# A change to a kernel

A Trainium2 kernel in raw Bass. Each change is traced through the code before it is run; then its result is given, and at the end why.

## The inputs

From the reference program:

~~~python
kernel_name = 'mk_lm_tower_d4_tok_ids256_r4_b9722d'
~~~

The reference program's inputs, by name, type and shape:

~~~text
x: int32 [4, 512]
mask_BSS_b0_1: bool [4, 512, 512]
fside_BSS_rel_dist: float32 [4, 512, 512]
L0_tok_atom_embed: float32 [100, 64]
L0_tok_neighbor_embed: float32 [100, 64]
L0_tok_w_rd: float32 [64]
L0_tok_w1: float32 [128, 64]
L0_tok_b1: float32 [64]
L0_tok_gamma: float32 [64]
L0_tok_beta: float32 [64]
L0_tok_w2: float32 [64, 64]
L0_tok_b2: float32 [64]
L0_attn_Wks: float32 [8, 64, 32]
L0_attn_Wqs: float32 [8, 64, 32]
L0_attn_Wvs: float32 [8, 64, 64]
L0_attn_Wo: float32 [8, 64, 64]
L0_ffn_gate_w: float32 [64, 16]
L0_ffn_gate_b: float32 [16]
L0_ffn_w1: float32 [16, 64, 128]
L0_ffn_b1: float32 [16, 128]
L0_ffn_w2: float32 [16, 128, 64]
L0_ffn_b2: float32 [16, 64]
L0_ffn_gamma: float32 [64]
L0_ffn_beta: float32 [64]
L1_attn_Wq: float32 [64, 64]
L1_attn_Wk: float32 [64, 64]
L1_attn_Wv: float32 [64, 64]
L1_ffn_W_gat: float32 [64, 16]
L1_ffn_att_src: float32 [4, 4]
L1_ffn_att_dst: float32 [4, 4]
L1_ffn_b_gat: float32 [16]
L1_ffn_ln_gamma: float32 [16]
L1_ffn_ln_beta: float32 [16]
L1_ffn_W1: float32 [4, 64, 128]
L1_ffn_b1: float32 [4, 128]
L1_ffn_W2: float32 [4, 128, 64]
L1_ffn_b2: float32 [4, 64]
L1_ffn_edge_index: int32 [2, 262144]
L2_attn_W_qkv: float32 [192, 64]
L2_attn_b_qkv: float32 [192]
L2_attn_kln_w: float32 [16, 1, 4]
L2_attn_kln_b: float32 [16, 1, 4]
L2_attn_vln_w: float32 [16, 1, 4]
L2_attn_vln_b: float32 [16, 1, 4]
L2_attn_W_proj: float32 [64, 64]
L2_attn_b_proj: float32 [64]
L2_ffn_router_w: float32 [8, 64]
L2_ffn_w1: float32 [8, 64, 64]
L2_ffn_b1: float32 [8, 64]
L2_ffn_w2: float32 [8, 64, 64]
L2_ffn_b2: float32 [8, 64]
L3_attn_Q: float32 [8, 32, 64]
L3_attn_K: float32 [8, 32, 64]
L3_attn_VO: float32 [8, 64, 64]
L3_ffn_ln1_w: float32 [64]
L3_ffn_ln2_w: float32 [64]
L3_ffn_wq: float32 [64, 64]
L3_ffn_wk: float32 [32, 64]
L3_ffn_wv: float32 [32, 64]
L3_ffn_wo: float32 [64, 64]
L3_ffn_router_w: float32 [8, 64]
L3_ffn_w1: float32 [8, 170, 64]
L3_ffn_w2: float32 [8, 64, 170]
L3_ffn_w3: float32 [8, 170, 64]
~~~

## The kernel

This version passes the check below. Parts that the changes do not touch are left out, as marked.

~~~python
from contextlib import ExitStack, contextmanager, nullcontext
import numpy as np
import concourse.bass as bass
from concourse import mybir
F32 = mybir.dt.float32
BF16 = mybir.dt.bfloat16
I32 = mybir.dt.int32
F8 = mybir.dt.float8e5
U8 = mybir.dt.uint8
U32 = mybir.dt.uint32
ALU = mybir.AluOpType
ACT = mybir.ActivationFunctionType
AX = mybir.AxisListType
P = 128
B, S, D = 4, 512, 64
NT = B * S // P
TB = S // P
N = B * S
# ... lines 19 to 25 left out
        self.sem = ctx.enter_context(nc.semaphore(name))
# ... lines 27 to 33 left out
    def at(self, k):
        return self.i * self.per + (self.start + k) if self.per else self.start + k
def bc(ap, axis, n):
    shape = list(ap.shape)
    shape.insert(axis, n)
    return ap.unsqueeze(axis).to_broadcast(shape)
# ... lines 40 to 42 left out
    at = {}
    a = 0
    for n, w in CONSTS.items():
        at[n] = out[:, a:a + w]
# ... lines 47 to 77 left out
def _program(nc, T, out, ctx):
# ... lines 79 to 86 left out
    PS = ctx.enter_context(nc.psum_tensor("PS", [P, 8, 512], F32))
# ... lines 88 to 106 left out
    H = sb("H", [P, NT, D])
    X = sb("X", [P, NT, D])
    XT2 = sb("XT2", [P, N])
# ... lines 110 to 114 left out
    C, a = {}, 0
    for n, w in CONSTS.items():
        C[n] = Cc[:, a:a + w]
        a += w
    W = {}
    KEYS, EDGE = 2176, 6144
    late = sb("late", [P, KEYS + EDGE])
# ... lines 122 to 124 left out
    for group, a, end in ((last_weights, 0, KEYS), (late_weights, KEYS, KEYS + EDGE)):
        for n in group:
            rows, cols = T["w_" + n].shape
# ... lines 128 to 138 left out
    def transposed(src, dst, width=D):
# ... lines 140 to 151 left out
            def _(eng):
                pe, act, _, _ = tallies()
                for c in range(4):
                    eng.wait_ge(tensor_done.sem, pe.at(4 * c + 4))
                    nc.scalar.copy(dst[:, c * 512:(c + 1) * 512], PS[0:width, c, :]).then_inc(act.up(), 1)
    def normalised(src, dst, eps=LN_EPS, center=True, gamma=None, beta=None, turned=None, act_fn=None, eps_out=None):
# ... lines 158 to 183 left out
            def _(eng):
                _, act, dve, _ = tallies()
                eng.wait_ge(vector_done.sem, dve.at(3 + 3 * center))
                nc.scalar.activation(st[:, 3, :], st[:, 2, :], ACT.Sqrt).then_inc(act.up(), 1)
                if act_fn is not None:
                    eng.wait_ge(vector_done.sem, dve.at(n))
                    nc.scalar.activation(dst[:], dst[:], act_fn).then_inc(act.up(), 1)
        if turned is not None:
            transposed(dst, turned, turned.shape[0])
    def projected(srcs, width, dst, bias=None, add=None):
# ... lines 194 to 197 left out
            def _(eng):
                pe, _, _, _ = tallies()
                for t in range(NT):
                    o = PS[:, t // per_bank, (t % per_bank) * width:(t % per_bank + 1) * width]
                    for j, (s, w) in enumerate(srcs):
                        ins = nc.tensor.matmul(o, s[:, t * P:(t + 1) * P], w(t) if callable(w) else w, start=(j == 0), stop=(j == len(srcs) - 1))
                    ins.then_inc(pe.up(), 1)
# ... lines 205 to 220 left out
            def _(eng):
                _, _, dve, _ = tallies()
                nc.vector.tensor_tensor(dst[:], x[:], y[:], ALU.add).then_inc(dve.up(), 1)
    arena = sb("arena", [P, 16384])
    def part(at, shape, dt=F32, rows=P):
# ... lines 226 to 233 left out
    identh = sb("identh", [P, P], BF16)
    causalh = sb("causalh", [P, P], BF16)
# ... lines 236 to 268 left out
    heads_added = Signal(ctx, nc, "heads_added")
    last_added = Signal(ctx, nc, "last_heads_added")
    def softmax_attention(nh, G, batch, project, vo_src, vo_of, values, dst, scale, entered, ones=1.0, causal=False, rope=None, after=None, weights=None):
        hr = P // nh
        NPAIR = nh // 2
        NV = vo_src.shape[-1] // D
        steps = [(g, c) for g in range(G) for c in range(TB)]
        U = len(steps)
        PU = 2 if rope else 1
        ahead = TB + 1
# ... lines 279 to 308 left out
        base = {x: x.count for x in (vo_turned, vo_ready, xo_ready, proj_done, roped, qk_ready, rows_done, max_done, split_done, max_turned, max_ready, cols_done,
                                     exp_done, later_zeroed, mixed, ctx_ready, heads_out, norm_step, heads_normed, heads_added, last_added)}
        at = lambda signal, k: base[signal] + k + 1
# ... lines 312 to 334 left out
        with nc.Block() as block:
            @block.tensor
            def _(eng):
# ... lines 338 to 351 left out
                def proj(g):
# ... lines 353 to 360 left out
                def rows(s):
# ... lines 362 to 490 left out
                    nc.scalar.copy(MT[:, g % 2, :], PSh[:, bank(("T", g, 0)), 0:S]).then_inc(max_ready.sem, 1)
# ... lines 492 to 524 left out
            def _(eng):
# ... lines 526 to 529 left out
                v.tensor_scalar(VO[:, :, D:D + 1].rearrange("p a b -> p (a b)"), C["last"].to_broadcast([P, 4]), ones, None, ALU.mult).then_inc(vo_ready.sem, 1)
                eng.wait_ge(vo_turned.sem, at(vo_turned, 0))
                nv = max(NV // 2, 1)
# ... lines 533 to 633 left out
            def _(eng):
# ... lines 635 to 639 left out
                def outs(g):
                    for p in range(NPAIR):
                        n = g * NPAIR + p
                        eng.wait_ge(heads_normed.sem, at(heads_normed, n))
                        for j in range(2):
# ... lines 645 to 648 left out
                            nc.gpsimd.tensor_tensor(y, y, ON[:, n % 2, j, :].rearrange("p (c d) -> p c d", d=D), ALU.add).then_inc(heads_added.sem, 1)
                def values_out(b):
                    rows = slice(b * TB, (b + 1) * TB)
                    entered.normed(eng, b)
                    nc.gpsimd.tensor_copy(XO[:, rows], values[:, rows]).then_inc(xo_ready.sem, 1)
                    eng.wait_ge(xo_ready.sem, at(xo_ready, 2 * b + 2))
                    nc.gpsimd.memset(XO[:, rows, D - 1:D], 1.0).then_inc(xo_ready.sem, 1)
# ... lines 656 to 668 left out
                for s, (g, c) in enumerate(steps):
                    if rope and c == 2 and g + 2 < G:
                        turned_pairs(g + 2)
                    if c == 1 and g >= 1:
# ... lines 673 to 680 stand in the diff
                          (max_done, U * NPAIR), (split_done, 5 * G), (max_turned, G), (max_ready, G), (cols_done, U * NPAIR), (exp_done, U * NPAIR), (later_zeroed, U * NPAIR if causal else 0),
                          (mixed, G * NPAIR), (ctx_ready, G * NPAIR), (heads_out, G * NPAIR), (norm_step, G * NPAIR), (heads_normed, G * NPAIR),
                          (heads_added, 2 * (G - 1) * NPAIR), (last_added, 2 * NPAIR)):
# ... lines 684 to 688 left out
    turned = Signal(ctx, nc, "keys_turned")
    keys_ready = Signal(ctx, nc, "keys_ready")
    diag_done = Signal(ctx, nc, "diag_done")
    masked = Signal(ctx, nc, "masked")
# ... lines 693 to 699 stand in the diff
                best_of = drafted[:, 16 * r + 8 * k:16 * r + 8 * k + 8]
                if r or k:
                    eng.wait_ge(dblock.sem, 4 * r + 2 * k)
# ... lines 703 to 708 stand in the diff
            if g >= 1:
# ... lines 710 to 715 left out
        base = {x: x.count for x in (vo_turned, vo_ready, xo_ready, proj_done, elu_part, qk_ready, diag_done, masked, turned, keys_ready, state_done, state_ready,
                                     mixed, ctx_ready, heads_out, norm_step, heads_normed, heads_added, last_added)}
        at = lambda signal, k: base[signal] + k + 1
# ... lines 719 to 721 left out
        NV = vo_src.shape[-1] // D
# ... lines 723 to 731 left out
        with nc.Block() as block:
            @block.sync
            def _(eng):
                for n in LATE:
                    eng.dma_start(W[n][:], held(n)).then_inc(late_in.sem, 16)
            @block.tensor
            def _(eng):
# ... lines 739 to 744 left out
                def proj(g):
# ... lines 746 to 851 left out
            def _(eng):
# ... lines 853 to 855 left out
                v.tensor_copy(VO[:, :, D:D + 1].rearrange("p a b -> p (a b)"), C["last"].to_broadcast([P, 4])).then_inc(vo_ready.sem, 1)
# ... lines 857 to 863 left out
                def outs(g):
                    for p in range(2):
# ... lines 866 to 871 left out
                        v.tensor_scalar(oden[:], o[:, :, :, D], eps, None, ALU.add).then_inc(norm_step.sem, 1)
# ... lines 873 to 875 left out
                        if n >= 2:
                            eng.wait_ge(heads_added.sem, at(heads_added, 2 * (n - 2) + 1))
# ... lines 878 to 880 left out
                        if g == G - 1:
                            eng.wait_ge(heads_normed.sem, at(heads_normed, n))
                            eng.wait_ge(heads_added.sem, at(heads_added, 4 * G - 5))
# ... lines 884 to 890 left out
                for g in range(G):
                    for p in range(2):
# ... lines 893 to 903 stand in the diff
                nc.gpsimd.tensor_copy(XO[:], values[:]).then_inc(xo_ready.sem, 1)
                eng.wait_ge(xo_ready.sem, at(xo_ready, 0))
                nc.gpsimd.memset(XO[:, :, D - 1:D], 1.0).then_inc(xo_ready.sem, 1)
                for n in range(2 * G - 2):
                    eng.wait_ge(heads_normed.sem, at(heads_normed, n))
                    for j in range(2):
                        b = batch(n // 2, j)
                        if 2 * n + j >= 1:
# ... lines 912 to 917 stand in the diff
                          (heads_normed, 2 * G), (heads_added, 4 * G - 4), (last_added, 4)):
# ... lines 919 to 922 left out
            def _(eng):
                pe, _, _, _ = tallies()
                for n, (l, r) in enumerate(pairs):
                    ins = nc.tensor.matmul(PS[0:D, 0, n * D:(n + 1) * D], l, r, start=True, stop=True)
                ins.then_inc(pe.up(), 1)
            @block.scalar
            def _(eng):
                pe, act, _, _ = tallies()
                eng.wait_ge(tensor_done.sem, pe.at(1))
                nc.scalar.copy(dst[:, 0:len(pairs) * D], PS[0:D, 0, 0:len(pairs) * D]).then_inc(act.up(), 1)
    pickh = sb("pickh", [P, 16], BF16)
    b2h = sb("b2h", [48, 3, 3, D], BF16)
    b2rest = sb("b2rest", [48, 3, D])
    L16 = sb("L16", [P, NT, 16])
# ... lines 937 to 951 left out
    turned_done = Signal(ctx, nc, "turned_done")
    hidden_done = Signal(ctx, nc, "hidden_done")
    mixed_done = Signal(ctx, nc, "mixed_done")
# ... lines 955 to 961 stand in the diff
        h0, m0, k0, c0, a0 = hidden_done.count, mixed_done.count, gated_done.count, out_copied.count, out_added.count
        RU = 2 if w3 else 3
        RG = 2 if w3 else 3
# ... lines 965 to 970 left out
        with nullcontext(block) as block:
            if aside is not None:
                @block.gpsimd
                def _(eng):
                    eng.wait_ge(gates_copied.sem, entered["quarter_copied"] + 2)
                    eng.wait_ge(gates_cast.sem, entered["quarter_copied"] + 2)
                    aside(eng)
# ... lines 978 to 980 left out
                def _(eng):
                    for q in range(B - 1):
                        for i in range(len(after.norms)):
                            after.centre(eng, q, i)
                            after.apply(eng, q, i)
            if store:
                @block.sync
                def _(eng):
                    for b in range(B):
                        eng.wait_ge(out_added.sem, a0 + b + 1)
                        eng.dma_start(out[b].rearrange("(t p) d -> p t d", p=P), dst[:, b * TB:(b + 1) * TB, :]).then_inc(written.sem, 16)
                    eng.wait_ge(written.sem, 16 * B)
            @block.tensor
            def _(eng):
# ... lines 995 to 1005 left out
                def gates(n):
# ... lines 1007 to 1078 left out
            def _(eng):
                for n in range(U + LAG + 2):
                    if n < U:
                        eng.wait_ge(hidden_done.sem, h0 + n + 1)
                        if w3:
# ... lines 1084 to 1086 left out
                            nc.vector.tensor_tensor(HM[0:rows, n % 2, :], ha, PS[0:rows, w3_bank(n), :], ALU.mult).then_inc(mixed_done.sem, 1)
# ... lines 1088 to 1094 left out
                        nc.vector.tensor_tensor(HG[0:rows, n % 4, :], ha, PS[0:rows, gate_bank(n), :], ALU.mult).then_inc(gated_done.sem, 1)
                        if n == 1:
                            entered["last_gates_out"]()
                        if between is not None:
                            between(eng, n)
                    if LAG + 1 <= n < U + LAG + 1 and tiles[n - LAG - 1][1] == T - 1:
# ... lines 1101 to 1106 stand in the diff
                        if q < B - 1:
                            if k == 0:
                                eng.wait_ge(out_added.sem, a0 + q + 1)
                                after.sums(eng, q, 0)
# ... lines 1111 to 1168 left out
    def features(w, srcs_T, dst, scale=None, bias=None):
        rows = dst.shape[0]
        with stage(pe=4, act=4) as (block, tallies):
            @block.tensor
            def _(eng):
                pe, _, _, _ = tallies()
                for c in range(4):
                    terms = w(c) if callable(w) else [(w, srcs_T[:, c * S:(c + 1) * S])]
                    for j, (l, r) in enumerate(terms):
                        ins = nc.tensor.matmul(PS[0:rows, c, :], l, r, start=(j == 0), stop=(j == len(terms) - 1))
                    ins.then_inc(pe.up(), 1)
            @block.scalar
            def _(eng):
                pe, act, _, _ = tallies()
                for c in range(4):
                    eng.wait_ge(tensor_done.sem, pe.at(c + 1))
                    nc.scalar.activation(dst[:, c * S:(c + 1) * S], PS[0:rows, c, :], ACT.Identity,
                                         bias=0.0 if bias is None else bias, scale=1.0 if scale is None else scale).then_inc(act.up(), 1)
# ... lines 1187 to 1193 left out
    Y = sb("Y", [P, NT, D])
    R = sb("R", [P, NT, D])
    KVm = sb("KVm", [D, B, D])
    MV = sb("MV", [D, 8 * D])
    notident = sb("notident", [P, P])
    w = lambda n: W["w_" + n][:]
    row = lambda n: W["r_" + n][:]
    NF = XT
# ... lines 1202 to 1296 left out
                v.tensor_copy(causalh[:], C["causal"]).then_inc(made.sem, 1)
# ... lines 1298 to 1520 left out
    one_gate = lambda e: [(slice(0, P), picked(e, P))]
    norm_steps = [Signal(ctx, nc, "norm_steps_q%d" % q) for q in range(4)]
# ... lines 1523 to 1537 left out
    class Norm:
        def __init__(self, src, dst, eps=LN_EPS, center=True, gamma=None, beta=None, plus=None):
            self.src, self.dst, self.eps, self.center, self.gamma, self.beta, self.plus = src, dst, eps, center, gamma, beta, plus
            self.done = (5 if center else 3) + (gamma is not None) + (beta is not None)
            self.steps = self.done + (plus is not None)
    class Entering:
        def __init__(self, norms):
            self.norms = norms
        def opened(self):
            self.base = [x.count for x in norm_steps]
            self.begins, n = [], 0
            for m in self.norms:
# ... lines 1550 to 1555 stand in the diff
            self.t0, self.x0 = tiles_turned.count, turned_copied.count
        def begin(self, eng, q, i):
            if self.begins[i]:
                eng.wait_ge(norm_steps[q].sem, self.base[q] + self.begins[i])
            return self.norms[i], self.base[q] + self.begins[i], slice(q * TB, (q + 1) * TB)
        def sums(self, eng, q, i):
            m, n, tq = self.begin(eng, q, i)
            if not m.center:
                return
            nc.vector.reduce_sum(st[:, 0, tq], m.src[:, tq], axis=AX.X).then_inc(norm_steps[q].sem, 1)
            eng.wait_ge(norm_steps[q].sem, n + 1)
            nc.vector.tensor_scalar(st[:, 1, tq], st[:, 0, tq], -1.0 / D, None, ALU.mult).then_inc(norm_steps[q].sem, 1)
        def centre(self, eng, q, i):
            m, n, tq = self.begin(eng, q, i)
            x = m.src[:, tq]
            if m.center:
                x = tA[:, tq]
                eng.wait_ge(norm_steps[q].sem, n + 2)
                nc.gpsimd.tensor_tensor(x, m.src[:, tq], bc(st[:, 1, tq], 2, D), ALU.add).then_inc(norm_steps[q].sem, 1)
                n += 3
                eng.wait_ge(norm_steps[q].sem, n)
            nc.gpsimd.tensor_tensor(tB[:, tq], x, x, ALU.mult).then_inc(norm_steps[q].sem, 1)
        def root(self, eng, q, i):
            m, n, tq = self.begin(eng, q, i)
            n += 4 if m.center else 1
            eng.wait_ge(norm_steps[q].sem, n)
            nc.vector.reduce_sum(st[:, 2, tq], tB[:, tq], axis=AX.X).then_inc(norm_steps[q].sem, 1)
            eng.wait_ge(norm_steps[q].sem, n + 1)
            nc.vector.tensor_scalar(st[:, 2, tq], st[:, 2, tq], 1.0 / D, m.eps, ALU.mult, ALU.add).then_inc(norm_steps[q].sem, 1)
        def apply(self, eng, q, i):
# ... lines 1586 to 1588 left out
            eng.wait_ge(norm_steps[q].sem, n)
            v.tensor_tensor(st[:, 3, tq], st[:, 2, tq], C["power"], ALU.pow).then_inc(norm_steps[q].sem, 1)
            n += 1
            eng.wait_ge(norm_steps[q].sem, n)
            v.tensor_tensor(m.dst[:, tq], tA[:, tq] if m.center else m.src[:, tq], bc(st[:, 3, tq], 2, D), ALU.mult).then_inc(norm_steps[q].sem, 1)
            for by, op in ((m.gamma, ALU.mult), (m.beta, ALU.add)):
                if by is not None:
                    n += 1
                    eng.wait_ge(norm_steps[q].sem, n)
                    v.tensor_tensor(m.dst[:, tq], m.dst[:, tq], bc(by, 1, TB), op).then_inc(norm_steps[q].sem, 1)
            if m.plus is not None:
                eng.wait_ge(norm_steps[q].sem, n + 1)
                to, l, r = m.plus
# ... lines 1602 to 1607 stand in the diff
            self.normed(eng, q)
            x = self.norms[-1].dst
            for t in range(TB):
                for r in range(2):
                    ins = nc.tensor.matmul(PS[r * D:(r + 1) * D, a, t * P:(t + 1) * P], x[:, q * TB + t, :], ident, start=True, stop=True, skip_group_check=bool(r))
            ins.then_inc(tiles_turned.sem, 1)
# ... lines 1614 to 1621 stand in the diff
        gv, ga = [s.count for s in gate_steps], [s.count for s in gate_exps]
        p0, c0 = products_done.count, products_copied.count
# ... lines 1624 to 1636 stand in the diff
                    aside(eng)
            if late:
                @block.sync
                def _(eng):
                    eng.wait_ge(late_in.sem, 16 * len(LATE))
            @block.vector
            def _(eng):
                v = nc.vector
                def norm(m, i, q):
                    own, tq = norm_steps[q], quarter(q)
                    base = nv[q] + first[norms.index(m)]
                    root = na[q] + 2 * norms.index(m)
                    x = m.src[:, tq]
                    if i or base > nv[q]:
                        eng.wait_ge(own.sem, base + i)
# ... lines 1652 to 1656 left out
                    elif k == 2:
                        eng.wait_ge(norm_roots[q].sem, root + 1)
                        v.reduce_sum(st[:, 2, tq], tB[:, tq], axis=AX.X).then_inc(own.sem, 1)
                    elif k == 3:
                        eng.wait_ge(norm_roots[q].sem, root + 2)
                        v.reciprocal(st[:, 3, tq], st[:, 3, tq]).then_inc(own.sem, 1)
                    elif k == 4:
                        v.tensor_tensor(m.dst[:, tq], tA[:, tq] if m.center else x, bc(st[:, 3, tq], 2, D), ALU.mult).then_inc(own.sem, 1)
                    elif k == 5 and m.gamma is not None:
                        v.tensor_tensor(m.dst[:, tq], m.dst[:, tq], bc(m.gamma, 1, TB), ALU.mult).then_inc(own.sem, 1)
# ... lines 1667 to 1671 left out
                def projection(h):
                    eng.wait_ge(quarter_projected.sem, q0 + (2 * h + 2 if single else 4))
                    for j, (_, width, dst, bias) in enumerate(proj):
# ... lines 1675 to 1678 left out
                            v.tensor_copy(d, p).then_inc(projection_out.sem, 1)
                        else:
# ... lines 1681 to 1686 stand in the diff
                            n = max(i for i in range(len(norms)) if first[i] <= k - q)
                            norm(norms[n], k - q - first[n], q)
                if products is not None and products[2] is not None:
                    eng.wait_ge(products_copied.sem, c0 + 1)
                    d = products[1][:, 0:len(products[0]) * D]
                    v.tensor_scalar(d, d, products[2], None, ALU.mult).then_inc(weights_scaled.sem, 1)
# ... lines 1693 to 1699 left out
                E, eps = gates
# ... lines 1701 to 1785 left out
            def _(eng):
                if norms:
                    nc.scalar.activation(idle[:, 0:1], C["eps"][:, 0:1], ACT.Sqrt).then_inc(table_set.sem, 1)
# ... lines 1789 to 1801 left out
                            nc.scalar.activation(st[:, 3, tq], st[:, 2, tq], ACT.Sqrt, bias=C["eps"][:, 0:1] if m.eps == LN_EPS else C["eps"][:, 1:2], scale=1.0 / D).then_inc(norm_roots[q].sem, 1)
                if products is not None:
                    eng.wait_ge(products_done.sem, p0 + 1)
                    nc.scalar.copy(products[1][:, 0:len(products[0]) * D], PS[0:D, 7, 0:len(products[0]) * D]).then_inc(products_copied.sem, 1)
                if gates is not None:
                    nc.scalar.activation(idle[:, 1:2], C["eps"][:, 0:1], ACT.Exp).then_inc(table_set.sem, 1)
                if turned is not None:
                    for q in range(4):
                        eng.wait_ge(tiles_turned.sem, t0 + q + 1)
                        nc.scalar.copy(turned[:, q * S:(q + 1) * S], PS[0:rows, q, :]).then_inc(turned_copied.sem, 1)
                if gates is None:
                    return
                for h in range(2):
# ... lines 1815 to 1817 left out
                    if gates[1] is not None:
                        eng.wait_ge(gate_steps[h].sem, when[h]["rest"])
                        nc.scalar.activation(tB[:, a, 0:gates[0]], tB[:, a, 0:gates[0]], ACT.Exp).then_inc(gate_exps[h].sem, 1)
# ... lines 1821 to 1824 left out
                then["gates_out"] = gates_out
# ... lines 1826 to 1832 stand in the diff
                    ins.then_inc(tiles_turned.sem, 1)
                def project(q):
                    eng.wait_ge(turned_copied.sem, x0 + q + 1)
                    for t in range(q * TB, (q + 1) * TB):
                        for j, (w_, width, _, _) in enumerate(proj):
# ... lines 1838 to 1846 stand in the diff
                    for n, (l, r) in enumerate(products[0]):
                        ins = nc.tensor.matmul(PS[0:D, 7, n * D:(n + 1) * D], l, r, start=True, stop=True)
                    ins.then_inc(products_done.sem, 1)
                long = len(norms) > 1 and norms[0].plus is not None
                for k in range(1, ready):
# ... lines 1852 to 1860 stand in the diff
                if turned is not None:
                    eng.wait_ge(turned_copied.sem, x0 + 4)
                if proj:
                    eng.wait_ge(projection_out.sem, o0 + 2 * len(proj))
# ... lines 1865 to 1878 left out
        for q in range(4):
            norm_steps[q].count += NS
            norm_roots[q].count += 2 * len(norms)
        for h in range(2):
            gate_exps[h].count += 0 if gates is None else 1 + (gates[1] is not None)
        for signal, k in ((weights_scaled, len(scales) + (products is not None and products[2] is not None)), (products_done, int(products is not None)),
# ... lines 1885 to 1900 stand in the diff
        def project(g, k, j):
            return [(slice(r * D, (r + 1) * D), w("a1_w" + "qk"[j])[r * D:(r + 1) * D], XT2[r * D:(r + 1) * D, (2 * g + r) * S:(2 * g + r + 1) * S]) for r in range(2)]
        softmax_attention(2, B // 2, lambda g, j: 2 * g + j, project, w("a1_wv"), lambda g, p: 0, X, H, 1.0, entered, ones=float(D) ** 0.5)
    C4 = 4
    HV, SV = 16, 20
# ... lines 1906 to 1946 left out
    def vector_steps(steps, waits={}):
        with stage(dve=len(steps)) as (block, tallies):
            @block.vector
            def _(eng):
                _, _, dve, _ = tallies()
                for f in steps:
                    f(nc.vector).then_inc(dve.up(), 1)
                    eng.wait_ge(vector_done.sem, dve.at(dve.k))
# ... lines 1955 to 1961 left out
    def graph_nodes():
        h4 = lambda: R[:, :, 0:16].rearrange("p t (h e) -> p t h e", e=4)
        steps = []
# ... lines 1965 to 1976 left out
            def _(eng):
                pe, _, _, _ = tallies()
                nc.tensor.matmul(PS[:, 4, 0:16 * SV], OHd[:, 1, 0, :], spread[:, 0, 0].rearrange("p h v -> p (h v)"), start=True, stop=True, skip_group_check=True).then_inc(pe.up(), 1)
            @block.scalar
            def _(eng):
                _, act, _, _ = tallies()
                nc.scalar.activation(PS[:, 0:4, 0:16 * (HV + 4)], vals[:, 0, 0, 0:1].unsqueeze(1).to_broadcast([P, 4, 16 * (HV + 4)]), ACT.Copy).then_inc(act.up(), 1)
            @block.vector
            def _(eng):
                _, _, dve, _ = tallies()
                for f in steps:
                    f(nc.vector).then_inc(dve.up(), 1)
                    eng.wait_ge(vector_done.sem, dve.at(dve.k))
# ... lines 1990 to 1992 left out
            def _(eng):
                pe, _, _, _ = tallies()
                for k in range(3):
                    ins = nc.tensor.matmul(PS[:, 7, 0:HV], identh[:, P - 1:P].to_broadcast([P, P]), tabS[:, k, :, NT - 1], start=(k == 0), stop=(k == 2))
                ins.then_inc(pe.up(), 1)
                for b in range(2):
                    ins = nc.tensor.matmul(PS[b * D:(b + 1) * D, 5, 0:NT], bins[:], C["bins"][:, b * NT:(b + 1) * NT], start=True, stop=True, skip_group_check=bool(b))
                ins.then_inc(pe.up(), 1)
            @block.vector
            def _(eng):
                pe, _, dve, _ = tallies()
                eng.wait_ge(tensor_done.sem, pe.at(1))
                nc.vector.tensor_copy(lone[:], PS[:, 7, 0:HV]).then_inc(dve.up(), 1)
                eng.wait_ge(vector_done.sem, dve.at(1))
                nc.vector.tensor_tensor(hatt[:, 0], lone[:], row("g_att_src"), ALU.mult).then_inc(dve.up(), 1)
                eng.wait_ge(tensor_done.sem, pe.at(2))
                nc.vector.tensor_copy(hits[:], PS[:, 5, 0:NT]).then_inc(dve.up(), 1)
# ... lines 2010 to 2041 left out
            def _(eng):
                pe, _, dve, _ = tallies()
                nc.tensor.transpose(PS[0:6, 5, 0:P], peak[:, 0:6], ident).then_inc(pe.up(), 1)
                eng.wait_ge(vector_done.sem, dve.at(2))
                nc.tensor.matmul(PS[:, 6, 0:6], ones8[0:6, :], peakT[0:6, 8:14], start=True, stop=True).then_inc(pe.up(), 1)
# ... lines 2047 to 2059 left out
        at = bass.ds(t * C4, C4) if not isinstance(t, int) else slice(t * C4, (t + 1) * C4)
# ... lines 2061 to 2069 left out
        at = bass.ds(i * 16, 16)
# ... lines 2071 to 2076 left out
        for k, dst in enumerate((srclo, srchi, dstlo, dsthi)):
# ... lines 2078 to 2114 left out
        at = slice(t * C4, (t + 1) * C4)
# ... lines 2116 to 2133 left out
    def graph_sums():
        def at(i, s, back, k, per):
            return i * (4 * per) + ((s - back + LAG) * per + k)
# ... lines 2137 to 2139 left out
        with nc.Block() as block:
            @block.tensor
            def _(eng):
                def f(i):
                    for s in range(4):
# ... lines 2145 to 2166 left out
                        for c in range(C4):
                            rows = slice(32 * c, 32 * c + 32)
# ... lines 2169 to 2232 left out
    def graph_end():
# ... lines 2234 to 2239 left out
        last = lambda n: PS[:, 4, 0:16 * SV].rearrange("p (t v) -> p t v", v=SV)[:, :, n]
        with nc.Block() as block:
            @block.sync
            def _(eng):
                for n in LAST:
                    eng.dma_start(W[n][:], held(n)).then_inc(last_in.sem, 16)
                eng.wait_ge(last_in.sem, 16 * len(LAST))
            @block.tensor
            def _(eng):
# ... lines 2249 to 2258 left out
                def sums(t):
# ... lines 2260 to 2266 left out
                def values(t):
# ... lines 2268 to 2275 left out
                    for c in range(C4):
                        rows = slice(32 * c, 32 * c + 32)
# ... lines 2278 to 2287 left out
            def _(eng):
                for t in range(STEPS - 1):
                    eng.wait_ge(weights_used.sem, t + 1)
                    if t >= 2:
                        eng.wait_ge(edges_summed.sem, t - 1)
                    nc.gpsimd.tensor_tensor(spread[:, t % 2], smasks[:, t % 4, :, 1].unsqueeze(3).to_broadcast([P, C4, 16, SV]),
                                            vals[:, t % 2].unsqueeze(2).to_broadcast([P, C4, 16, SV]), ALU.mult).then_inc(edges_spread.sem, 1)
# ... lines 2295 to 2309 left out
                nc.scalar.activation(idle[:, 0:1], C["eps"][:, 0:1], ACT.Sqrt).then_inc(table_set.sem, 1)
                eng.wait_ge(feature_steps.sem, 9)
                nc.scalar.activation(st[:, 2, :], s1, ACT.Sqrt, bias=C["eps"][:, 0:1], scale=1.0 / 16).then_inc(feature_root.sem, 1)
            @block.vector
            def _(eng):
# ... lines 2315 to 2399 left out
                v.tensor_tensor(feats, last(slice(0, HV)), own, ALU.add).then_inc(feature_steps.sem, 1)
                v.tensor_tensor(extra, last(slice(HV, SV)), extra, ALU.add).then_inc(feature_steps.sem, 1)
# ... lines 2402 to 2411 left out
                feat(v.tensor_tensor(feats, feats, bc(row("g_ln_gamma"), 1, NT), ALU.mult))
                eng.wait_ge(feature_root.sem, 1)
                feat(v.reciprocal(st[:, 3, :], st[:, 2, :]))
                feat(v.tensor_tensor(feats, feats, bc(st[:, 3, :], 2, 16), ALU.mult))
# ... lines 2416 to 2422 stand in the diff
        graph_lone()
        graph_lists()
        graph_sums()
        graph_end()
        then = {}
# ... lines 2428 to 2434 stand in the diff
    bkv, gkv, tkv = (part(4224 + 128 * k, [2 * D]) for k in range(3))
# ... lines 2436 to 2454 left out
    def kv_weights(eng):
# ... lines 2456 to 2469 left out
            step(v.tensor_tensor(four, four, bc(quads[:, 0], 2, 4), ALU.subtract))
# ... lines 2471 to 2478 stand in the diff
        schedule = [(k - SKEW * q, q) for k in range(LAST + SKEW * (B - 1)) for q in reversed(range(B)) if 0 <= k - SKEW * q < LAST]
# ... lines 2480 to 2549 left out
                nc.scalar.activation(idle[:, 0:1], C["eps"][:, 0:1], ACT.Gelu).then_inc(table_set.sem, 1)
# ... lines 2551 to 2559 left out
            def _(eng):
                nc.gpsimd.tensor_tensor(H[:], H[:], X[:], ALU.add).then_inc(skip_added.sem, 1)
                for q in range(B - 1):
                    z = KVC[:, quarter(q)]
                    eng.wait_ge(kv_steps[q].sem, LAST)
                    nc.gpsimd.tensor_tensor(z, z, bc(gkv, 1, TB), ALU.mult).then_inc(kv_affine[q].sem, 1)
                    eng.wait_ge(kv_affine[q].sem, 1)
                    nc.gpsimd.tensor_tensor(z, z, bc(tkv, 1, TB), ALU.add).then_inc(kv_affine[q].sem, 1)
# ... lines 2568 to 2618 left out
    def l2_ffn(after):
        then = {}
# ... lines 2621 to 2624 left out
    def l3_attn(entered, after):
        def project(g, k, j):
            b, n = divmod(g, 2)
            return [(slice(0, P), w("a3_wqk")[j * D:(j + 1) * D, n * P:(n + 1) * P], XT2[j * D:(j + 1) * D, b * S:(b + 1) * S])]
# ... lines 2629 to 2657 stand in the diff
    f = {}
    o["consts"] = constants()
# ... lines 2660 to 2667 left out
    W = {}
    R = {}
# ... lines 2670 to 2706 left out
    NF, F = 12, 114
    rows = lambda a: np.pad(a.reshape(-1, D), ((0, NF * F - 8 * 170), (0, 0))).reshape(NF, F, D)
# ... lines 2709 to 2722 left out
def kernel(**inputs):
# ... lines 2724 to 2727 left out
    T = {n: nc.dram_tensor("in_" + n, list(a.shape), mybir.dt.from_np(a.dtype), kind="ExternalInput").ap() for n, a in arrays.items()}
# ... lines 2729 to 2732 left out
~~~

## The check

Each version is built for the chip and then run in the instruction-level simulator with its race detector on. The run must end, and the outputs must be finite and agree with the reference within bounds. A version can fail by a data race, a semaphore race, a deadlock, NaN or inf, wrong values, a read of memory that it has not written, or a refusal by the build. The simulator fills memory that was never written with NaN and refuses most reads of bytes that still belong to an earlier tile.

## Change 1, to the kernel above

~~~diff
--- before.py
+++ after.py
@@ -673,8 +673,13 @@
                         outs(g - 1)
                         for q in done_with(g - 1) if after is not None else ():
                             for i in range(len(after.norms)):
+                                if i == 0:
+                                    eng.wait_ge(heads_added.sem, at(heads_added, 2 * g * NPAIR - 1))
                                 after.centre(eng, q, i)
-                                after.apply(eng, q, i)
+                                if not rope:
+                                    after.apply(eng, q, i)
+                    if after is not None and rope and c == 3 and g >= 1:
+                        after.apply(eng, g - 1, 0)
                 eng.wait_ge(heads_added.sem, at(heads_added, 2 * (G - 1) * NPAIR - 1))
         for signal, k in ((turned_copied, B), (tiles_turned, B), (products_done, int(weights is not None)), (products_copied, int(weights is not None)),
                           (weights_scaled, 0 if weights is None else 1 + len(weights["scales"])), (vo_turned, 1), (vo_ready, 3), (xo_ready, 2 + 2 * B), (proj_done, G * PU), (roped, 2 * PU * G if rope else 0), (qk_ready, 2 * G), (rows_done, U * NPAIR),
@@ -693,7 +698,7 @@
     state_done = Signal(ctx, nc, "state_done")
     state_ready = Signal(ctx, nc, "state_ready")
     elu_part = Signal(ctx, nc, "elu_part")
-    def linear_attention(G, batch, project, vo_src, vo_of, values, dst, eps):
+    def linear_attention(G, batch, project, vo_src, vo_of, values, dst, eps, after):
         def draw(eng, r):
             part_of = key[:, r * EPP // G:(r + 1) * EPP // G]
             for k in range(2):
@@ -703,6 +708,8 @@
                 nc.vector.max(best_of, part_of).then_inc(dblock.sem, 1)
                 eng.wait_ge(dblock.sem, 4 * r + 2 * k + 1)
                 nc.vector.match_replace(part_of, best_of, part_of, GONE).then_inc(dblock.sem, 1)
+        after.opened()
+        normed_at = {2 * q + 3: q for q in range(B - 1)}
         units = [("P", g, 0) for g in range(min(2, G))]
         for g in range(G):
             units += [("D", g, 0), ("D", g, 1), ("T", g, 0)]
@@ -893,11 +900,16 @@
                         a = bank(("D", g, p))
                         eng.wait_ge(diag_done.sem, at(diag_done, 2 * g + p))
                         v.tensor_tensor(AT[:, p].rearrange("p j c n -> p (j c) n"), PS[:, a:a + 2, :].rearrange("p j (c n) -> p (j c) n", n=P), bc(C["lower"], 1, 2 * TB), ALU.mult).then_inc(masked.sem, 1)
+                    if g in normed_at:
+                        after.root(eng, normed_at[g], 0)
                     if g >= 1:
                         outs(g - 1)
                     draw(eng, g)
                     if g + 2 < G:
                         elu(g + 2)
+                    if g + 1 in normed_at:
+                        eng.wait_ge(heads_added.sem, at(heads_added, 4 * g - 1))
+                        after.sums(eng, normed_at[g + 1], 0)
                 outs(G - 1)
             @block.gpsimd
             def _(eng):
@@ -912,6 +924,9 @@
                             eng.wait_ge(heads_added.sem, at(heads_added, 2 * n + j - 1))
                         y = dst[:, b * TB:(b + 1) * TB, :]
                         nc.gpsimd.tensor_tensor(y, y, ON[:, n % 2, j, :].rearrange("p (c d) -> p c d", d=D), ALU.add).then_inc(heads_added.sem, 1)
+                    if n % 4 == 3:
+                        after.centre(eng, n // 4, 0)
+                        after.apply(eng, n // 4, 0)
                 eng.wait_ge(heads_added.sem, at(heads_added, 4 * G - 5))
         for signal, k in ((vo_turned, 1), (vo_ready, 3), (xo_ready, 2), (proj_done, G), (elu_part, 4 * G), (qk_ready, 2 * G), (diag_done, 2 * G), (masked, 2 * G), (turned, G),
                           (keys_ready, G), (state_done, G), (state_ready, G), (mixed, 2 * G), (ctx_ready, 2 * G), (heads_out, 2 * G), (norm_step, 4 * G),
@@ -955,7 +970,7 @@
     gated_done = Signal(ctx, nc, "gated_done")
     out_copied = Signal(ctx, nc, "out_copied")
     out_added = Signal(ctx, nc, "out_added")
-    def experts(E, T, rows, w1, w2, act_fn, gate, base, dst, b1=None, w3=None, b2=None, store=False, aside=None, block=None, entered=None, between=None, after=None):
+    def experts(E, T, rows, w1, w2, act_fn, gate, base, dst, b1=None, w3=None, b2=None, store=False, aside=None, block=None, entered=None, between=None, after=None, ahead=None):
         tiles = [(b, i) for b in range(B) for i in range(T)]
         U = len(tiles)
         u0, g0, d0, t0 = up_done.count, gates_done.count, down_done.count, turned_done.count
@@ -1101,6 +1116,8 @@
                         b = tiles[n - LAG - 1][0]
                         y = slice(b * TB, (b + 1) * TB)
                         eng.wait_ge(turned_done.sem, t0 + b + 1)
+                        if ahead is not None and b == B - 1:
+                            ahead.complete(eng, b)
                         nc.vector.tensor_tensor(dst[:, y, :], PS[:, out_bank(b), 0:TB * D].rearrange("p (t d) -> p t d", d=D), base[:, y, :], ALU.add).then_inc(out_added.sem, 1)
                     if after is not None and n > LAG + T:
                         q, k = divmod(n - LAG - 1 - T, T)
@@ -1550,6 +1567,7 @@
                 self.begins.append(n)
                 self.ready = n + (8 if m.center else 5) + (m.gamma is not None) + (m.beta is not None)
                 n = self.ready + (m.plus is not None)
+            self.steps = n
             for x in norm_steps:
                 x.count += n
         def received(self):
@@ -1602,6 +1620,8 @@
                 v.tensor_tensor(to[:, tq], l[:, tq], r[:, tq], ALU.add).then_inc(norm_steps[q].sem, 1)
         def normed(self, eng, q):
             eng.wait_ge(norm_steps[q].sem, self.base[q] + self.ready)
+        def complete(self, eng, q):
+            eng.wait_ge(norm_steps[q].sem, self.base[q] + self.steps)
         def copied(self, q):
             return self.x0 + q + 1
         def turn(self, eng, q, a):
@@ -1614,8 +1634,11 @@
         def turned_out(self, eng, q, a):
             eng.wait_ge(tiles_turned.sem, self.t0 + q + 1)
             nc.scalar.copy(XT2[:, q * S:(q + 1) * S], PS[:, a, :]).then_inc(turned_copied.sem, 1)
-    def entry(norms=(), turned=None, proj=(), gates=None, products=None, scales=(), late=False, aside=None, block=None, then=None, beside=None):
+    def entry(norms=(), turned=None, proj=(), gates=None, products=None, scales=(), late=False, aside=None, block=None, then=None, beside=None, ahead=None):
         quarter = lambda q: slice(q * TB, (q + 1) * TB)
+        last = B - 1
+        if ahead is not None:
+            ahead.received()
         first = [sum(m.steps for m in norms[:i]) for i in range(len(norms))]
         NS = sum(m.steps for m in norms)
         nv, na = [s.count for s in norm_steps], [s.count for s in norm_roots]
@@ -1624,13 +1647,18 @@
         t0, x0, q0, o0 = tiles_turned.count, turned_copied.count, quarter_projected.count, projection_out.count
         y0, z0, w0 = quarter_gates.count, gates_copied.count, weights_scaled.count
         rows = None if turned is None else turned.shape[0]
-        out = norms[-1].dst if norms else None
+        out = norms[-1].dst if norms else ahead.norms[-1].dst if ahead is not None else None
         ready = first[-1] + norms[-1].done if norms else 0
         when = [{}, {}]
         single = len(proj) == 1
         bank = lambda j, h: 4 + 2 * (h if single else j)
         column = lambda t: t % 8 // 2 if single else t // 2
         with (nc.Block() if block is None else nullcontext(block)) as block:
+            if ahead is not None:
+                @block.gpsimd
+                def _(eng):
+                    ahead.centre(eng, last, 0)
+                    ahead.apply(eng, last, 0)
             if aside is not None:
                 @block.gpsimd
                 def _(eng):
@@ -1681,6 +1709,9 @@
                             v.tensor_tensor(d, p, bc(bc(bias, 1, 2), 1, 4), ALU.add).then_inc(projection_out.sem, 1)
                 for w_, by in scales:
                     v.tensor_scalar(w_, w_, by, None, ALU.mult).then_inc(weights_scaled.sem, 1)
+                if ahead is not None:
+                    ahead.sums(eng, last, 0)
+                    ahead.root(eng, last, 0)
                 for k in range(NS + 3):
                     for q in reversed(range(4)):
                         if 0 <= k - q < NS:
@@ -1826,7 +1857,10 @@
             @block.tensor
             def _(eng):
                 def turn(q):
-                    eng.wait_ge(norm_steps[q].sem, nv[q] + ready)
+                    if ahead is None:
+                        eng.wait_ge(norm_steps[q].sem, nv[q] + ready)
+                    else:
+                        ahead.normed(eng, q)
                     for t in range(q * TB, (q + 1) * TB):
                         for r in range(rows // D):
                             ins = nc.tensor.matmul(PS[r * D:(r + 1) * D, q, (t - q * TB) * P:(t - q * TB + 1) * P], out[:, t, :], ident, start=True, stop=True, skip_group_check=bool(r))
@@ -1838,9 +1872,11 @@
                             r = slice((t % 2) * D, (t % 2 + 1) * D)
                             ins = nc.tensor.matmul(PS[:, bank(j, t // 8) + t % 2, column(t) * width:(column(t) + 1) * width], turned[r, t * P:(t + 1) * P], w_[r], start=True, stop=True, skip_group_check=True)
                     ins.then_inc(quarter_projected.sem, 1)
-                def dense(n):
+                def dense(n, a=6):
                     for _ in range(n):
-                        nc.tensor.matmul(PS[:, 6, :], identh[:], bc(identh[:], 1, TB), start=True, stop=True, skip_group_check=True)
+                        nc.tensor.matmul(PS[:, a, :], identh[:], bc(identh[:], 1, TB), start=True, stop=True, skip_group_check=True)
+                if ahead is not None:
+                    dense(2)
                 if norms:
                     dense(5 if len(norms) > 1 and norms[0].plus is not None else 4)
                 if products is not None:
@@ -1852,9 +1888,15 @@
                     eng.wait_ge(norm_steps[0].sem, nv[0] + k)
                     dense(5 if long and k < ready - 1 else 3 if products is not None and not gates and len(norms) == 1 and k < ready - 1 else 1 if k == ready - 1 else 2)
                 for q in range(5):
+                    if ahead is not None and q == last:
+                        if proj:
+                            project(q - 1)
+                        for k in range(ahead.ready - 4, ahead.ready):
+                            eng.wait_ge(norm_steps[q].sem, ahead.base[q] + k)
+                            dense(2, q)
                     if turned is not None and q < 4:
                         turn(q)
-                    if proj and q >= 1:
+                    if proj and q >= 1 and (ahead is None or q != last):
                         project(q - 1)
                 if gates is None:
                     return
@@ -1885,16 +1927,16 @@
                           (products_copied, int(products is not None)), (tiles_turned, 4 if turned is not None else 0), (turned_copied, 4 if turned is not None else 0),
                           (table_set, bool(norms) + (gates is not None)), (quarter_projected, 4 if proj else 0), (projection_out, 2 * len(proj)), (quarter_gates, 4 if gates else 0), (gates_copied, 2 if gates else 0), (gates_cast, 2 if gates else 0)):
             signal.count += k
-    def l0_attn():
+    def l0_attn(after):
         entry([Norm(H, X)], turned=XT2[:], products=([(w("a0_wvT")[:, h * D:(h + 1) * D], w("a0_wo")[:, h * D:(h + 1) * D]) for h in range(8)], MV, None))
         def project(g, k, j):
             b, n = divmod(g, 2)
             return [(slice(0, P), w("a0_wqk")[j * D:(j + 1) * D, n * P:(n + 1) * P], XT2[j * D:(j + 1) * D, b * S:(b + 1) * S])]
-        linear_attention(2 * B, lambda g, j: g // 2, project, MV[:], lambda g, p: 2 * (g % 2) + p, X, H, 1e-9)
-    def l0_ffn(after):
+        linear_attention(2 * B, lambda g, j: g // 2, project, MV[:], lambda g, p: 2 * (g % 2) + p, X, H, 1e-9, after)
+    def l0_ffn(ahead, after):
         then = {}
         with nc.Block() as block:
-            entry([Norm(H, X)], turned=XT2[:], proj=[(w("f0_gate"), 16, L16, row("f0_gate_b"))], gates=(16, None), late=True, block=block, then=then)
+            entry(ahead=ahead, turned=XT2[:], proj=[(w("f0_gate"), 16, L16, row("f0_gate_b"))], gates=(16, None), late=True, block=block, then=then)
             experts(16, 16, P, lambda e: w("f0_w1")[:, e // 2 * P:(e // 2 + 1) * P], lambda e: w("f0_w2")[:, e * D:(e + 1) * D],
                     ACT.Relu, one_gate, X, Y, b1=lambda e: w("f0_b1")[:, e:e + 1], b2=b2h[:, 0], aside=bins_folded, between=keys_drawn, block=block, entered=then, after=after)
     def l1_attn(entered):
@@ -2416,7 +2458,7 @@
                 feat(v.reduce_sum(sg[:, 0], feats.rearrange("p t (h e) -> p t e h", e=4), axis=AX.X))
                 feat(v.scalar_tensor_tensor(out=L16[:, :, 0:4], in0=sg[:, 0], scalar=0.25, in1=bc(mean_beta, 1, NT), op0=ALU.mult, op1=ALU.add))
         table_set.count += 1
-    def l1_ffn():
+    def l1_ffn(after):
         entry([Norm(H, X)], turned=XT2[:], proj=[(w("g_w"), 16, hn, None)], aside=graph_zeros, beside=first_edges)
         graph_nodes()
         graph_peaks()
@@ -2428,7 +2470,7 @@
         with nc.Block() as block:
             entry(gates=(4, None), block=block, then=then)
             experts(4, 4, P, lambda e: w("f1_w1")[:, e // 2 * P:(e // 2 + 1) * P], lambda e: w("f1_w2")[:, e * D:(e + 1) * D],
-                    ACT.Gelu, one_gate, H, H, b1=lambda e: w("f1_b1")[:, e:e + 1], b2=b2h[:, 1], block=block, entered=then)
+                    ACT.Gelu, one_gate, H, H, b1=lambda e: w("f1_b1")[:, e:e + 1], b2=b2h[:, 1], block=block, entered=then, after=after)
     KVC = part(0, [NT, 2 * D])
     KVS = part(2048, [NT, 2 * D])
     wkv = part(4096, [2 * D])
@@ -2471,8 +2513,8 @@
         for x, names in ((gkv, ("a2_kln_w", "a2_vln_w")), (tkv, ("a2_kln_b", "a2_vln_b"))):
             for k, name in enumerate(names):
                 step(v.tensor_copy(x[:, k * D:(k + 1) * D], row(name)))
-    def l2_attn():
-        entry([Norm(H, X)], turned=XT2[:], aside=kv_weights)
+    def l2_attn(ahead):
+        entry(ahead=ahead, turned=XT2[:], aside=kv_weights)
         quarter = lambda q: slice(q * TB, (q + 1) * TB)
         four = lambda x, q: x[:, quarter(q)].rearrange("p t (g d) -> p t g d", d=4)
         SKEW, LAST = 2, 5
@@ -2629,29 +2671,32 @@
         softmax_attention(4, 2 * B, lambda g, j: g // 2, project, w("a3_vo"), lambda g, p: 2 * (g % 2) + p, X, H, 1.0 / 8.0, entered, after=after,
                           weights={"pairs": [(w("f3_wv")[:, (h // 2) * D:(h // 2 + 1) * D], w("f3_wo")[:, h * D:(h + 1) * D]) for h in range(4)], "out": MV[:, 0:4 * D], "by": w("f3_ln1")[0:D],
                                    "scales": [(w("f3_wq"), w("f3_ln1")), (w("f3_wk"), w("f3_ln1"))]})
-    def l3_ffn(entered):
+    def l3_ffn(entered, after):
         def project(g, k, j):
             return [(slice(0, P), w("f3_w" + "qk"[k])[j * D:(j + 1) * D], XT2[j * D:(j + 1) * D, g * S:(g + 1) * S])]
         softmax_attention(4, B, lambda g, j: g, project, MV[:, 0:4 * D], lambda g, p: p, R, X, 0.25, entered,
-                          causal=(causalh[:], C["lower"]), rope=(C["cos"], C["sin"]))
+                          causal=(causalh[:], C["lower"]), rope=(C["cos"], C["sin"]), after=after)
         then = {}
         with nc.Block() as block:
-            entry([Norm(X, R, eps=1e-6, center=False, gamma=row("f3_ln2"), plus=(Y, H, X))], turned=XT2[:],
+            entry(ahead=after, turned=XT2[:],
                   proj=[(w("f3_router"), 8, L16[:, :, 0:8], None)], gates=(8, 1e-9), block=block, then=then)
             F = 114
             experts(8, 12, F, lambda i: w("f3_w1")[:, i // 2 * F:(i // 2 + 1) * F], lambda i: w("f3_w2")[:, i * D:(i + 1) * D], ACT.Silu,
-                    lambda i: [(slice(0, F), w("f3_spans").bitcast(BF16)[:, i * F:(i + 1) * F])], Y, Y, w3=lambda i: w("f3_w3")[:, i // 2 * F:(i // 2 + 1) * F], store=True, block=block, entered=then)
-    l0_attn()
+                    lambda i: [(slice(0, F), w("f3_spans").bitcast(BF16)[:, i * F:(i + 1) * F])], Y, Y, w3=lambda i: w("f3_w3")[:, i // 2 * F:(i // 2 + 1) * F], store=True, block=block, entered=then, ahead=after)
+    to_gates = Entering([Norm(H, X)])
+    l0_attn(to_gates)
     to_attn = Entering([Norm(Y, X, gamma=row("f0_gamma"), beta=row("f0_beta"), plus=(H, H, X)), Norm(H, X)])
-    l0_ffn(to_attn)
+    l0_ffn(to_gates, to_attn)
     l1_attn(to_attn)
-    l1_ffn()
-    l2_attn()
+    to_mixing = Entering([Norm(H, X)])
+    l1_ffn(to_mixing)
+    l2_attn(to_mixing)
     to_attn = Entering([Norm(H, X)])
     l2_ffn(to_attn)
     to_causal = Entering([Norm(H, X), Norm(X, R, eps=1e-6, center=False)])
     l3_attn(to_attn, to_causal)
-    l3_ffn(to_causal)
+    to_gates = Entering([Norm(X, R, eps=1e-6, center=False, gamma=row("f3_ln2"), plus=(Y, H, X))])
+    l3_ffn(to_causal, to_gates)
 def laid_out(i):
     g = lambda n: np.asarray(i[n])
     o = {}
~~~

### Trace

**Step 1. Hunks in order.**
- Softmax gpsimd: a `heads_added` wait before `centre`; with `rope`, `apply` moves to c == 3.
- `linear_attention`: takes `after`, calls `opened()`, sets `normed_at`. Vector gains `root` and `sums`, gpsimd gains `centre` and `apply`. Touches H, X, tA, tB, st, `norm_steps[0..2]`.
- `experts`: `ahead.complete` before the last quarter's sum.
- `Entering`: `steps` and `complete`.
- `entry`: `ahead`; quarter 3 normalised by vector and gpsimd; `turn` waits on `ahead.normed`; `dense` takes a bank, 6 or 3.
- Callers: `to_gates` (twice) and `to_mixing` replace three in-entry norms.

**Step 2. Counts of one entering norm.** Centred: `sums` gives 1 and 2, `centre` 3 and 4, `root` 5 and 6, `apply` 7 and 8; `ready` = 8 and `steps` = 8. For l3 (`center=False`, gamma, plus): `centre` 1, `root` 2 and 3, pow 4, multiply 5, gamma 6, plus 7. `ready` = 5 + 1 = 6, `steps` = 7. `root` waits n + 1 = 1, which `centre` supplies. `complete` waits base + 7, the plus step. The counts agree.

**Step 3. Linear attention, G = 8.** `normed_at` = {3: 0, 5: 1, 7: 2}. At g = 2, vector runs `outs(1)`, then waits `at(heads_added, 7)` = base + 8. Gpsimd trips n = 0..3 give 8 increments, and n = 3 needs only `outs(1)`, issued earlier. `sums(0)` brings the count to 2, and `centre(0)` on gpsimd, after n = 3, waits for 2. At g = 3, `root(0)` waits for 4 and stands before `outs(2)`; gpsimd's `apply(0)` needs 6. No cycle forms, because `root(0)` does not need n = 4.
Middle trip: g = 4 waits 16, n = 7 closes it, root at g = 5. Last: g = 6 waits 24, n = 11 closes it, root at g = 7. Trips n = 12 and 13 follow `apply(2)`, whose root comes before `outs(6)`. `outs(7)` waits for the final `heads_added`, 28, and gpsimd reaches it without needing `outs(7)`.

**Step 4. Is H stable when quarter q is read?** `batch(n // 2, j)` is n // 4, so n = 0..3 adds to quarter 0 only. Vector reads H after all eight increments. Gpsimd `centre` waits on `sums`, which waited on those increments, so the add is complete before `centre` reads. Elementwise work keeps each core in its own partitions as well. This read is ordered.

**Step 5. Does `apply` overwrite X too early in l0?** `values` is X. `nc.gpsimd.tensor_copy(XO[:], values[:])` is followed by a wait at `at(xo_ready, 0)`, so X has been read before any head is added. The projections read XT2. The first `apply` stands after n = 3, later on the same queue. Whether tA or tB share bytes with the linear scratch (`elu`, AT) cannot be told: those definitions are left out. This remains an open risk.

**Step 6. `opened()` bases.** In l0 it follows `entry`, so base includes that entry's 8. l0_ffn's `entry(ahead=...)` has NS = 0 and adds nothing to `norm_steps`. The next `Entering` then has its base above the 8 already reserved. Quarter 3 reaches that base only in this entry. Where `experts` calls `opened()` is left out, but either place gives the same count.

**Step 7. Entry, quarter 3, gpsimd and vector.** Vector: `ahead.sums`, then `ahead.root`. Gpsimd: `ahead.centre` waits 2, `apply` waits 6. `begin` with `begins[0]` = 0 does not wait. The source quarter 3 of H was last written in an earlier Block by vector, through `last_added` or `out_added`. In l2, `kv_weights` now queues behind `apply` on gpsimd. Nothing printed in that entry waits on kv_weights before `apply`. Its buffers already lived beside tA and tB norms in the passing entry.

**Step 8. PE in entry.** q = 0..2: `turn(q)`, with `project(q - 1)` from q = 1. At q = 3: `project(2)` first, then waits base + 4..7 with `dense(2, 3)`, then `turn(3)`, and the second `project` is skipped by `q != last`. At q = 4: `project(3)`. Each quarter is projected once, so `quarter_projected` gets four. For l3 the waits are base + 2..5, all reachable.
Is bank 3 free for `dense`? Its only reader here is ScalarE's copy of quarter 3, behind `tiles_turned` t0 + 4, which `turn(3)` supplies. `turn` uses `start=True`, so the dense values are overwritten; matmuls complete in program order. Bank 6 takes two matmuls at the beginning; `project` for h = 1 comes later on PE, and vector reads it only after that. No other engine shares either bank.

**Step 9. No-norm paths.** `out` takes `ahead.norms[-1].dst`: X for l0 and l2, R for l3. `ready` = 0 makes `range(1, ready)` empty. Vector's `range(NS + 3)` does nothing. The Sqrt preload and its `table_set` increment vanish together with `bool(norms)`.

**Step 10. Softmax with rope, G = 4, NPAIR = 2.** At g = 1, c = 1: `outs(0)` gives 4 adds and the wait is base + 2·1·2 = 4. At g = 3 it is 12, the final gpsimd total. `apply` at c == 3 runs for g = 1, 2, 3, quarters 0, 1, 2. `centre` precedes it by two steps, so vector's `root` can proceed. `done_with` and the vector calls are left out; with batch g the quarter is g − 1. For l3_attn the added wait equals adds already issued on that queue.
`apply` writes R, which `values_out` reads; that copy is waited on before its memset. PE's turn of R feeds scores that precede the heads of that quarter. The plus writes Y = H + X; no printed attention line uses Y, and H is final.

**Step 11. Experts.** In l3, Y quarters 0..2 were written in the previous Block. Quarter 3's plus runs in the shared Block, and `complete` waits base + 7 before vector reads and writes Y. In l1, T = 4: `sums` for q comes at k = 0, up to n = LAG + 13, inside U + LAG + 2 = LAG + 18. The line where `root` runs is left out; a k beyond 3 would hang it. `centre` waits on sums, which wait on `out_added`, so H is complete; X is free there since PE reads XT2.

**Step 12. tB in the gates.** In l3, gpsimd writes tB quarter 3 and vector's reduce consumes it ahead of `turn(3)`. The half-1 gates need the projection after that turn, so the reuse is ordered.

**Step 13. Weighing.** No printed line gives a fault. Open points are overlap of tA and tB with the linear scratch, which would be a race, and the hidden `root` placement in `experts` and softmax. The riskiest new access is the experts' read of Y quarter 3 while gpsimd produces it, closed by `ahead.complete(eng, b)`. The forecast is a pass, with a race as the likeliest alternative.

Verdict before the run: it passes the check (chance of passing: 77 in 100).

### Result

The version passed the check. It also gave the right result on a Trainium2 chip.

## Why change 1 passed

A near version failed with a data race:

~~~text
RaceCondition: Single-core race (core 0)
READ(Y) without proper synchronization with prior op WRITE(Y) which is Pool instruction #344, but this READ is only synchronized with Pool instructions through #343.
Prior Instruction I-11315 :  PL TensorTensor wait:S[norm_steps_q3]>=78 out=[dt.float32@Y_set+768:[[1024, 128], [1, 256]]] in=[dt.float32@H_set+768:[[1024, 128], [1, 256]], dt.float32@X_set+768:[[1024, 128], [1, 256]]] op=AluOpType.add  update:S[norm_steps_q3]++1
[cut]
~~~

From that version to this one (the hunks that bear on the fault; 2 others are left out):

~~~diff
--- before.py
+++ after.py
@@ -971,5 +971,5 @@
     out_copied = Signal(ctx, nc, "out_copied")
     out_added = Signal(ctx, nc, "out_added")
-    def experts(E, T, rows, w1, w2, act_fn, gate, base, dst, b1=None, w3=None, b2=None, store=False, aside=None, block=None, entered=None, between=None, after=None):
+    def experts(E, T, rows, w1, w2, act_fn, gate, base, dst, b1=None, w3=None, b2=None, store=False, aside=None, block=None, entered=None, between=None, after=None, ahead=None):
         tiles = [(b, i) for b in range(B) for i in range(T)]
         U = len(tiles)
@@ -1117,4 +1117,6 @@
                         y = slice(b * TB, (b + 1) * TB)
                         eng.wait_ge(turned_done.sem, t0 + b + 1)
+                        if ahead is not None and b == B - 1:
+                            ahead.complete(eng, b)
                         nc.vector.tensor_tensor(dst[:, y, :], PS[:, out_bank(b), 0:TB * D].rearrange("p (t d) -> p t d", d=D), base[:, y, :], ALU.add).then_inc(out_added.sem, 1)
                     if after is not None and n > LAG + T:
@@ -1566,4 +1568,5 @@
                 self.ready = n + (8 if m.center else 5) + (m.gamma is not None) + (m.beta is not None)
                 n = self.ready + (m.plus is not None)
+            self.steps = n
             for x in norm_steps:
                 x.count += n
@@ -1618,4 +1621,6 @@
         def normed(self, eng, q):
             eng.wait_ge(norm_steps[q].sem, self.base[q] + self.ready)
+        def complete(self, eng, q):
+            eng.wait_ge(norm_steps[q].sem, self.base[q] + self.steps)
         def copied(self, q):
             return self.x0 + q + 1
@@ -2678,5 +2683,5 @@
             F = 114
             experts(8, 12, F, lambda i: w("f3_w1")[:, i // 2 * F:(i // 2 + 1) * F], lambda i: w("f3_w2")[:, i * D:(i + 1) * D], ACT.Silu,
-                    lambda i: [(slice(0, F), w("f3_spans").bitcast(BF16)[:, i * F:(i + 1) * F])], Y, Y, w3=lambda i: w("f3_w3")[:, i // 2 * F:(i // 2 + 1) * F], store=True, block=block, entered=then)
+                    lambda i: [(slice(0, F), w("f3_spans").bitcast(BF16)[:, i * F:(i + 1) * F])], Y, Y, w3=lambda i: w("f3_w3")[:, i // 2 * F:(i // 2 + 1) * F], store=True, block=block, entered=then, ahead=after)
     to_gates = Entering([Norm(H, X)])
     l0_attn(to_gates)
~~~

The easiest place to break is Y quarter 3 in the last layer. Gpsimd now makes it in `ahead.apply(eng, last, 0)`, inside the same Block in which VectorE later reads it as `base[:, y, :]`. PE's `turn` goes through `normed`, which waits for `ready` = 6, the gamma step. The plus that writes Y is step 7, so everything that hangs on `turn` is ordered only behind step 6.

The near version's message shows this. Pool instruction #344 is the TensorTensor add of H and X into Y, waiting `norm_steps_q3` >= 78. Since that wait is base + 6, the base is 72 and its completion brings 79. The READ(Y) was synchronized only through #343, likely the gamma multiply. The printed part of the message does not name the reader; the repair puts its one new wait directly before VectorE's `dst`/`base` add in `experts`, which reads those bytes of Y, so that add is the reader.

Here `self.steps = n` is 7, `complete` waits for base + 7 = 79, and `ahead=after` reaches the branch `b == B - 1` just before the add. Quarters 0 to 2 were finished in the earlier Block.

The rule is in the message and the Trainium skill's overview: engines run independently and are ordered only by semaphores. Inside one Block, when one engine reads what another wrote, a wait must cover the instruction that wrote the bytes; a count that ends at the step before it does not.

The trace in hindsight. Step 11 decided it, with step 2's counts of 6 and 7: the experts' add waits for the plus step. Step 6 is false in "base includes that entry's 8": an in-entry `Norm(H, X)` has `done` = 5 and adds 5 to `norm_steps`; 8 belongs to `Entering`. The conclusion survives, because the base is read from the live count. Step 8's "No other engine shares either bank" is false as written: ScalarE copies quarter 3 out of bank 3, and VectorE reads projections from bank 6. What holds is the order that the same step gives, since those reads come behind semaphores that PE raises after its `dense` matmuls. Step 7 rested partly on "already lived beside tA and tB norms in the passing entry", an argument from passing code. Steps 5, 10 and 11 leaned on left-out lines: the linear scratch, `done_with`, and the placement of `root` in `experts`. The pass settles for the simulator that these cause no race or hang; the chip run adds a right result.

To carry over. When a norm with a trailing plus moves to another engine, check that each reader of the plus's output in the same Block waits for a count that covers the plus step, since the `ready` count of an `Entering` that ends with such a norm covers only the normalised tensor.
